# A change to a kernel

A Trainium2 kernel in Tile for eight cores. Each change is traced through the code before it is run; then its result is given, and at the end why.

## The inputs

From the reference program:

~~~python
kernel_name = 'mk_adaln_d1_jaxref_r4_60af2d'
~~~

The reference program's inputs, by name, type and shape, before any split over the cores:

~~~text
L0_attn_x: bfloat16 [4, 2048, 256]
L0_attn_Wq: bfloat16 [256, 256]
L0_attn_Wk: bfloat16 [256, 256]
L0_attn_Wv: bfloat16 [256, 256]
L0_attn_Wo: bfloat16 [256, 256]
L0_attn_bo: bfloat16 [256]
L0_attn_proj: bfloat16 [16, 64, 16]
L0_ffn_router_prob: bfloat16 [4, 512, 4]
L0_ffn_norm_w: bfloat16 [256]
L0_ffn_norm_b: bfloat16 [256]
L0_ffn_q_w: bfloat16 [256, 256]
L0_ffn_q_b: bfloat16 [256]
L0_ffn_k_w: bfloat16 [256, 256]
L0_ffn_k_b: bfloat16 [256]
L0_ffn_v_w: bfloat16 [256, 256]
L0_ffn_v_b: bfloat16 [256]
L0_ffn_o_w: bfloat16 [256, 256]
L0_ffn_o_b: bfloat16 [256]
L0_c: bfloat16 [4, 256]
L0_wmod: bfloat16 [256, 1536]
~~~

## The kernel

This version passes the check below.

~~~python
import numpy as np
import ml_dtypes
import concourse.bass as bass
from concourse import mybir
from concourse.libnrt import (
    TRN2_NUM_CORES_PER_NODE,
    PhysicalAddress,
    get_dma_mask_from_physical,
    logical_to_physical_core_id,
)
BF = mybir.dt.bfloat16
F32 = mybir.dt.float32
ALU = mybir.AluOpType
ACTF = mybir.ActivationFunctionType
AX = mybir.AxisListType
ET = mybir.EngineType
GAMMA = 0.7
DEN_MAX = 1.0e36
RDEN_MAX = 1.4e32
EPS_F = 1e-6
EPS_LN = 1e-5
QBLOCKS = [(0, 512), (512, 256), (768, 128), (896, 128)]
def input_shard_spec():
    return {
        "L0_attn_x": (("core_a", "core_b"), "hbm", None),
        "L0_c": (("core_a", "core_b"), None),
    }
def _const_bf16():
    ident = np.eye(128, dtype=np.float32)
    ind = np.zeros((128, 1024), np.float32)
    for h in range(16):
        ind[h, h * 64:(h + 1) * 64] = -1.0
        ind[16 + h, h * 64:(h + 1) * 64] = -1.0
    ind8 = np.zeros((128, 8), np.float32)
    for h in range(8):
        ind8[h * 16:(h + 1) * 16, h] = 0.5
    m2 = np.zeros((128, 34), np.float32)
    m2[0:64, 0:16] = 1.0
    m2[64:128, 16:32] = 1.0
    m2[0:64, 32] = 1.0
    m2[64:128, 33] = 1.0
    return np.concatenate([ident, ind, ind8, m2], axis=1).astype(ml_dtypes.bfloat16)
def _const_f32():
    p = np.arange(128)
    out = np.zeros((8, 128, 15 + 512), np.float32)
    within = np.where(p < 32, p, np.where((p >= 64) & (p < 96), p - 32, 10000))
    main = (within < 64)
    for r in range(8):
        for seg in range(2):
            m = 256 >> (2 * (r % 2) + seg)
            for c in range(2):
                out[r, :, seg * 2 + c] = (c * 128 + p) < m
            for pair in range(4):
                out[r, :, 4 + seg * 4 + pair] = (pair * 64 + within) < m
            out[r, :, 15 + seg * 256:15 + (seg + 1) * 256] = (np.arange(256) < m)[None, :]
        out[r, :, 12] = main
        out[r, :, 13] = np.where(main, -3.0e38, 0.0)
        out[r, :, 14] = np.where(main, GAMMA, -2.0 * GAMMA)
    return out
def _phys(rank_logical, node_id_4):
    return logical_to_physical_core_id(rank_logical, node_id_4, trn_type="TRN2")
def _engines(src, dst, count):
    free = get_dma_mask_from_physical(src, dst)
    mine = [e for e in range(16) if free >> e & 1][:count]
    return sum(1 << e for e in mine), len(mine)
def kernel(tc, ins, outs):
    nc = tc.nc
    out = outs[0]
    node = TRN2_NUM_CORES_PER_NODE
    cb_t = nc.inline_tensor(_const_bf16(), name="cst_b")
    cf_t = nc.inline_tensor(_const_f32(), name="cst_f")
    IN = {k.replace("L0_", ""): v for k, v in ins.items()}
    NB = len(QBLOCKS)
    with (
        tc.sbuf_pool(name="sb", bufs=1) as sb,
        tc.sbuf_pool(name="wk", bufs=2) as wk,
        tc.psum_pool(name="ps", bufs=2) as ps,
    ):
        KVloc = sb.tile([128, 8, 33], F32, name="KVloc")
        KVrem = sb.tile([128, 8, 33], F32, name="KVrem")
        KL = [sb.tile([128, 4, 512], BF, name=f"KL{g}") for g in range(2)]
        KR = [sb.tile([128, 4, 512], BF, name=f"KR{g}") for g in range(2)]
        VL = [sb.tile([128, 4, 8, 64], BF, name=f"VL{g}") for g in range(2)]
        VR = [sb.tile([128, 4, 8, 64], BF, name=f"VR{g}") for g in range(2)]
        OUTS = [sb.tile([128, n // 128, 256], BF, name=f"OUT{j}") for j, (_, n) in enumerate(QBLOCKS)]
        OREC = [nc.dram_tensor(f"orec{j}", [8, n // 128, 128, 256], BF) for j, (_, n) in enumerate(QBLOCKS)]
        coll = tc.collective(
            replica_groups=[list(range(8))],
            shared_outs=[KVrem[:]] + [t[:] for t in KR + VR + OREC],
            sems=3 + NB,
        )
        with coll as cc:
            s_kv, s_g0, s_g1 = cc.sems[:3]
            s_out = cc.sems[3:]
            def big(name="big"):
                return ps.tile([128, 1024], F32, tag="big", name=name)
            def mm(name="mm"):
                return ps.tile([128, 512], F32, tag="mm", name=name)
            def mmb(name="mmb"):
                return ps.tile([128, 512], BF, tag="mm", name=name)
            def acc(name="acc"):
                return ps.tile([128, 512], F32, tag="acc", name=name)
            nc.scalar.preload_act_table_set("natural_log_exp_and_others")
            X = sb.tile([128, 8, 256], BF, name="X")
            xv = IN["attn_x"][0].rearrange("(t p) d -> p t d", p=128)
            CBI = sb.tile([128, 128], BF, name="CBI")
            CB = sb.tile([128, 1066], BF, name="CB")
            CF = sb.tile([128, 527], F32, name="CF")
            WN = {}
            def load_w(eng, key):
                t = sb.tile([128, 2, 256], BF, name="wn_" + key)
                eng.dma_start(out=t[:], in_=IN[key].rearrange("(c p) d -> p c d", p=128))
                WN[key] = t
            nc.sync.dma_start(out=X[:, 0:4, :], in_=xv[:, 0:4, :])
            cT = sb.tile([128, 2], BF, name="cT")
            nc.scalar.dma_start(out=cT[:], in_=IN["c"][0].rearrange("(k p) -> p k", p=128))
            nc.scalar.dma_start(out=X[:, 4:8, :], in_=xv[:, 4:8, :])
            nc.sync.dma_start(out=CBI[:], in_=cb_t[:, 0:128])
            load_w(nc.sync, "attn_Wk")
            WM = sb.tile([128, 2, 1536], BF, name="WM")
            wmv = IN["wmod"].rearrange("(k p) n -> p k n", p=128)
            PJ = sb.tile([128, 8, 16], BF, name="PJ")
            nc.scalar.dma_start(
                out=PJ[:],
                in_=IN["attn_proj"].rearrange("h m d -> (h m) d").rearrange("(j p) d -> p j d", p=128),
            )
            nc.sync.dma_start(out=WM[:, :, 0:512], in_=wmv[:, :, 0:512])
            nc.sync.dma_start(out=CB[:], in_=cb_t[:, 128:1194])
            load_w(nc.sync, "attn_Wv")
            load_w(nc.sync, "attn_Wq")
            nc.sync.dma_start(out=WM[:, :, 512:1536], in_=wmv[:, :, 512:1536])
            load_w(nc.sync, "attn_Wo")
            pid = nc.sync.partition_id()
            nc.sync.dma_start(out=CF[:], in_=cf_t[bass.ds(pid, 1), :, :].rearrange("o p f -> (o p) f"))
            BO = sb.tile([128, 256], BF, name="BO")
            OB = sb.tile([128, 256], BF, name="OB")
            nc.sync.dma_start(out=BO[:], in_=IN["attn_bo"][:].unsqueeze(0).to_broadcast([128, 256]))
            NWC = sb.tile([128, 2], BF, name="NWC")
            NBC = sb.tile([128, 2], BF, name="NBC")
            nc.sync.dma_start(out=NWC[:], in_=IN["ffn_norm_w"].rearrange("(k p) -> p k", p=128))
            nc.sync.dma_start(out=NBC[:], in_=IN["ffn_norm_b"].rearrange("(k p) -> p k", p=128))
            for key in ("ffn_k_w", "ffn_q_w", "ffn_v_w", "ffn_o_w"):
                load_w(nc.sync, key)
            nc.sync.dma_start(out=OB[:], in_=IN["ffn_o_b"][:].unsqueeze(0).to_broadcast([128, 256]))
            QBb = sb.tile([128, 4], BF, name="QBb")
            VBb = sb.tile([128, 4], BF, name="VBb")
            nc.gpsimd.memset(VBb[:], 0.0)
            qbv = IN["ffn_q_b"].rearrange("(r a d) -> a d r", a=2, d=32)
            vbv = IN["ffn_v_b"].rearrange("(r a d) -> a d r", a=2, d=32)
            for a in range(2):
                for du in range(2):
                    nc.sync.dma_start(out=QBb[a * 64 + du * 32:a * 64 + du * 32 + 32, :], in_=qbv[a])
                nc.sync.dma_start(out=VBb[a * 64:a * 64 + 32, :], in_=vbv[a])
            ident = CBI[:]
            IND = CB[:, 0:1024]
            IND8 = CB[:, 1024:1032]
            M2 = CB[:, 1032:1066]
            qlim = CF[:, 13:14]
            coef = CF[:, 14:15]
            PJN = sb.tile([128, 2, 4, 128], BF, name="PJN")
            nc.vector.memset(PJN[:], 0.0)
            epsT = sb.tile([128, 1], F32, name="epsT")
            nc.vector.memset(epsT[:], EPS_LN)
            ones_b = sb.tile([128, 128], BF, name="ones_b")
            nc.gpsimd.memset(ones_b[:], 1.0)
            ST = {}
            for nm in ("K", "Q"):
                ST[nm] = sb.tile([128, 1024], BF, name="ST" + nm)
                nc.vector.memset(ST[nm][:], 0.0)
            V1 = sb.tile([128, 8, 8, 33], BF, name="V1")
            nc.gpsimd.memset(V1[:, :, :, 32:33], 1.0)
            PJv = PJ[:].rearrange("p (c j) d -> p c j d", c=2)
            for j in range(4):
                for a in range(2):
                    nc.gpsimd.tensor_copy(
                        out=PJN[a * 64:a * 64 + 64, :, j, (2 * j + a) * 16:(2 * j + a) * 16 + 16],
                        in_=PJv[a * 64:a * 64 + 64, :, j, :],
                    )
            e0 = sb.tile([128, 2], F32, name="e0")
            sil = sb.tile([128, 2], BF, name="sil")
            nc.scalar.activation(e0[:], cT[:], ACTF.Exp, scale=-1.0)
            nc.vector.tensor_scalar(e0[:], e0[:], 1.0, None, ALU.add)
            nc.vector.reciprocal(e0[:], e0[:])
            nc.vector.tensor_tensor(sil[:], cT[:], e0[:], ALU.mult)
            WT = {}
            def wtrans(key):
                tp = mmb("tr_w")
                for ic in range(2):
                    for oc in range(2):
                        nc.tensor.transpose(
                            tp[:, ic * 256 + oc * 128:ic * 256 + (oc + 1) * 128],
                            WN[key][:, oc, ic * 128:(ic + 1) * 128], ident,
                        )
                return tp
            def wplain(key):
                tp = wtrans(key)
                t = sb.tile([128, 2, 256], BF, name="wt_" + key)
                nc.scalar.copy(t[:].rearrange("p a b -> p (a b)"), tp[:])
                WT[key] = t
            st6 = sb.tile([128, 8, 6], F32, name="st6")
            mv = sb.tile([128, 8, 2], F32, name="mv")
            rs = sb.tile([128, 8], F32, name="rs")
            xh = sb.tile([128, 8, 256], BF, name="xh", tag="xh")
            hT = [sb.tile([128, 1024], BF, name=f"hT{c}") for c in range(2)]
            def rstd(dst, var):
                nc.scalar.activation(dst, var, ACTF.Ln, bias=epsT[:])
                nc.scalar.activation(dst, dst, ACTF.Exp, scale=-0.5)
            MC = sb.tile([128, 4], F32, name="MC")
            def mod_cols():
                mc = mm("modc")
                for i in range(4):
                    for k in range(2):
                        nc.tensor.matmul(
                            mc[:, i:i + 1], WM[:, k, i * 128:(i + 1) * 128], sil[:, k:k + 1],
                            start=(k == 0), stop=(k == 1),
                        )
                nc.vector.tensor_copy(out=MC[:, 0:2], in_=mc[:, 0:2])
                nc.vector.tensor_scalar(MC[:, 2:4], mc[:, 2:4], 1.0, None, ALU.add)
            def ln1(g):
                for t in range(4 * g, 4 * g + 4):
                    nc.vector.bn_stats(st6[:, t, :], X[:, t, :])
                    nc.vector.bn_aggr(mv[:, t, :], st6[:, t, :])
                rstd(rs[:, 4 * g:4 * g + 4], mv[:, 4 * g:4 * g + 4, 1])
                for t in range(4 * g, 4 * g + 4):
                    nc.vector.tensor_scalar(
                        xh[:, t, :], X[:, t, :], mv[:, t, 0:1], rs[:, t:t + 1], ALU.subtract, ALU.mult
                    )
                if g == 0:
                    mod_cols()
                for c in range(2):
                    tp = mmb("tr_h")
                    for i in range(4):
                        nc.tensor.transpose(
                            tp[:, i * 128:(i + 1) * 128], xh[:, 4 * g + i, c * 128:(c + 1) * 128], ident
                        )
                    nc.scalar.activation(
                        hT[c][:, g * 512:(g + 1) * 512], tp[:], ACTF.Identity,
                        bias=MC[:, c:c + 1], scale=MC[:, 2 + c:3 + c],
                    )
            wplain("attn_Wk")
            ln1(0)
            ln1(1)
            PD = [sb.tile([128, 512], BF, name=f"PD{c}") for c in range(2)]
            for c in range(2):
                tp = mmb("tr_p")
                for j in range(4):
                    nc.tensor.transpose(tp[:, j * 128:(j + 1) * 128], PJN[:, c, j, :], ident)
                nc.scalar.copy(PD[c][:], tp[:])
            MX = {n: sb.tile([128, 8, 16], F32, name="MX" + n) for n in "KQ"}
            FT = {n: [sb.tile([128, 1024], BF, name=f"FT{n}{c}") for c in range(2)] for n in "KQ"}
            SQ = {n: [sb.tile([128, 1024], BF, name=f"SQ{n}{c}", tag=f"SQ{c}") for c in range(2)] for n in "KQ"}
            NN = {n: sb.tile([128, 8, 16], F32, name="NN" + n) for n in "KQ"}
            def proj_T(n, g):
                w = WT["attn_W" + n.lower()]
                sl = slice(g * 512, (g + 1) * 512)
                for c in range(2):
                    p = acc("pT") if n == "K" else mm("pT")
                    for ic in range(2):
                        nc.tensor.matmul(
                            p[:], w[:, ic, c * 128:(c + 1) * 128], hT[ic][:, sl],
                            start=(ic == 0), stop=(ic == 1),
                        )
                    nc.scalar.activation(FT[n][c][:, sl], p[:], ACTF.Copy, scale=0.25)
                    if n == "K":
                        nc.gpsimd.tensor_tensor(SQ[n][c][:, sl], FT[n][c][:, sl], FT[n][c][:, sl], ALU.mult)
                    else:
                        nc.scalar.activation(SQ[n][c][:, sl], p[:], ACTF.Square, scale=0.25)
                nn = mm("nn")
                for i in range(4):
                    t = 4 * g + i
                    for c in range(2):
                        nc.tensor.matmul(
                            nn[:, i * 16 + c * 8:i * 16 + c * 8 + 8],
                            SQ[n][c][:, t * 128:(t + 1) * 128], IND8, start=True, stop=True,
                        )
                nc.scalar.copy(NN[n][:, 4 * g:4 * g + 4, :], nn[:, 0:64].rearrange("p (t h) -> p t h", h=16))
            def pass1(n, t):
                b = big("xw1")
                for c in range(2):
                    nc.tensor.matmul(
                        b[:, c * 512:(c + 1) * 512], FT[n][c][:, t * 128:(t + 1) * 128], PD[c][:],
                        start=True, stop=True,
                    )
                nc.vector.tensor_reduce(
                    MX[n][:, t, :], b[:].rearrange("p (h m) -> p h m", m=64), AX.X, ALU.max
                )
            def shift(n, g):
                sh = wk.tile([128, 4, 16], F32, name="sh")
                shb = wk.tile([128, 4, 32], BF, name="shb")
                nc.gpsimd.tensor_tensor(
                    sh[:], MX[n][:, 4 * g:4 * g + 4, :], NN[n][:, 4 * g:4 * g + 4, :], ALU.add
                )
                nc.gpsimd.tensor_copy(out=shb[:, :, 0:16], in_=sh[:])
                nc.gpsimd.tensor_tensor(shb[:, :, 16:32], sh[:], shb[:, :, 0:16], ALU.subtract)
                tp = mmb("tr_s")
                for i in range(4):
                    nc.tensor.transpose(tp[0:32, i * 128:(i + 1) * 128], shb[:, i, :], ident)
                nc.scalar.copy(ST[n][0:32, g * 512:(g + 1) * 512], tp[0:32, :])
            def vproj(t2):
                p = mm("vp")
                for u in range(2):
                    t = 2 * t2 + u
                    for ic in range(2):
                        nc.tensor.matmul(
                            p[:, u * 256:(u + 1) * 256], hT[ic][:, t * 128:(t + 1) * 128], WT["attn_Wv"][:, ic, :],
                            start=(ic == 0), stop=(ic == 1),
                        )
                nc.scalar.copy(
                    V1[:, 2 * t2:2 * t2 + 2, :, 0:32], p[:].rearrange("p (t r d) -> p t r d", t=2, d=32)
                )
            def pass2K(t):
                b = big("xw2")
                for c in range(2):
                    nc.tensor.matmul(
                        b[:, c * 512:(c + 1) * 512], FT["K"][c][:, t * 128:(t + 1) * 128], PD[c][:],
                        start=True, stop=False,
                    )
                    nc.tensor.matmul(
                        b[:, c * 512:(c + 1) * 512], ST["K"][:, t * 128:(t + 1) * 128],
                        IND[:, c * 512:(c + 1) * 512], start=False, stop=True,
                    )
                ek = wk.tile([128, 1024], BF, name="ek")
                nc.scalar.activation(ek[:], b[:], ACTF.Exp)
                for p in range(8):
                    nc.tensor.matmul(
                        kvacc[:, p * 33:p * 33 + 33], ek[:, p * 128:(p + 1) * 128], V1[:, t, p, :],
                        start=(t == 0 and p == 0), stop=(t == 7 and p == 7), skip_group_check=True,
                    )
            silb = sb.tile([128, 2, 128], BF, name="silb")
            for k in range(2):
                nc.vector.tensor_copy(out=silb[:, k, :], in_=sil[:, k:k + 1].to_broadcast([128, 128]))
            MR = sb.tile([128, 4, 256], F32, name="MR")
            for s in range(2):
                mr = mm("modr")
                for k in range(2):
                    nc.tensor.matmul(
                        mr[:], silb[:, k, :], WM[:, k, 512 + s * 512:1024 + s * 512],
                        start=(k == 0), stop=(k == 1),
                    )
                nc.scalar.copy(MR[:, 2 * s:2 * s + 2, :].rearrange("p a b -> p (a b)"), mr[:])
            SBr = MR[:, 1, :]
            CB1 = sb.tile([128, 256], F32, name="CB1")
            nc.vector.tensor_scalar(CB1[:], MR[:, 2, :], 1.0, None, ALU.add)
            def clamp(i, name, eng):
                dst = sb.tile([128, 256], F32, name=name)
                sg = wk.tile([128, 256], F32, name="sg", bufs=1)
                ab = wk.tile([128, 256], F32, name="ab", bufs=1)
                eng.tensor_scalar(sg[:], MR[:, i, :], 0.0, 2.0, ALU.is_ge, ALU.mult)
                eng.tensor_scalar(sg[:], sg[:], -1.0, None, ALU.add)
                eng.tensor_tensor(ab[:], sg[:], MR[:, i, :], ALU.mult)
                eng.tensor_scalar(ab[:], ab[:], 0.25, None, ALU.max)
                eng.tensor_tensor(dst[:], sg[:], ab[:], ALU.mult)
                return dst
            GA = clamp(0, "GA", nc.vector)
            BOG = sb.tile([128, 256], F32, name="BOG")
            nc.gpsimd.tensor_tensor(BOG[:], BO[:], GA[:], ALU.mult)
            X1 = sb.tile([128, 8, 256], F32, name="X1")
            for t in range(8):
                nc.gpsimd.tensor_tensor(X1[:, t, :], X[:, t, :], BOG[:], ALU.add)
            proj_T("K", 0)
            for t in range(4):
                pass1("K", t)
            shift("K", 0)
            proj_T("K", 1)
            for t in range(4, 8):
                pass1("K", t)
            shift("K", 1)
            wplain("attn_Wv")
            vproj(0)
            vproj(1)
            kvacc = acc("kvacc")
            for t in range(4):
                pass2K(t)
            vproj(2)
            vproj(3)
            for t in range(4, 8):
                pass2K(t)
            wplain("attn_Wq")
            proj_T("Q", 0)
            for t in range(4):
                pass1("Q", t)
            shift("Q", 0)
            vs = acc("vs")
            for t in range(8):
                nc.tensor.matmul(
                    vs[:, 0:264], ones_b[:], V1[:, t, :, :].rearrange("p a b -> p (a b)"),
                    start=(t == 0), stop=(t == 7),
                )
            kvf = KVloc[:].rearrange("p a b -> p (a b)")
            nc.vector.tensor_scalar(kvf, vs[:, 0:264], EPS_F, None, ALU.mult)
            nc.vector.tensor_tensor(kvf, kvf, kvacc[:, 0:264], ALU.add)
            NE = 16
            def pair_send(transfers, sem):
                for arm in tc.SwitchCoreId([ET.Pool], n=4 * node):
                    lg = arm.logical
                    base = lg - lg % 8
                    me = arm.pa.phys
                    dst = _phys(base + ((lg % 8) ^ 1), arm.node_id_4)
                    mask, cnt = _engines(me, dst, NE)
                    assert cnt == NE, cnt
                    pa = PhysicalAddress.from_phys(dst)
                    for o, i in transfers:
                        cc.remote_dma(o, i, remote_sem=sem, pid=pa.pnc, routing_id=pa.rid, dma_engine_mask=mask)
            pair_send([(KVrem[:], KVloc[:])], s_kv)
            cc.wait_inc(s_kv, NE, acquire=[KVrem[:]])
            EQ = sb.tile([128, 8, 1024], BF, name="EQ", tag="EQ")
            def pass2Q(g):
                sl = slice(g * 512, (g + 1) * 512)
                for p2 in range(4):
                    b = big("xwq")
                    for i in range(2):
                        p = 2 * p2 + i
                        c = p // 4
                        nc.tensor.matmul(
                            b[:, i * 512:(i + 1) * 512], PD[c][:, (p % 4) * 128:(p % 4 + 1) * 128],
                            FT["Q"][c][:, sl], start=True, stop=False,
                        )
                        nc.tensor.matmul(
                            b[:, i * 512:(i + 1) * 512], IND[:, p * 128:(p + 1) * 128],
                            ST["Q"][:, sl], start=False, stop=True,
                        )
                    nc.scalar.activation(
                        EQ[:, 2 * p2:2 * p2 + 2, sl], b[:].rearrange("p (a b) -> p a b", a=2), ACTF.Exp
                    )
            for g in range(2):
                nc.gpsimd.memset(VL[g][:, :, :, 32:64], 1.0)
            pass2Q(0)
            WOG = sb.tile([128, 2, 256], BF, name="WOG")
            tp = wtrans("attn_Wo")
            for ic in range(2):
                nc.vector.tensor_tensor(WOG[:, ic, :], tp[:, ic * 256:(ic + 1) * 256], GA[:], ALU.mult)
            NWM = sb.tile([128, 4], F32, name="NWM")
            NBM = sb.tile([128, 4], F32, name="NBM")
            nwf = sb.tile([128, 2], F32, name="nwf")
            nc.vector.tensor_copy(out=nwf[:], in_=NWC[:])
            for s in range(2):
                nc.vector.tensor_tensor(NWM[:, 2 * s:2 * s + 2], NWC[:], CF[:, 2 * s:2 * s + 2], ALU.mult)
                nc.vector.tensor_tensor(NBM[:, 2 * s:2 * s + 2], NBC[:], CF[:, 2 * s:2 * s + 2], ALU.mult)
            QB = sb.tile([128, 4], F32, name="QB")
            nc.vector.tensor_copy(out=QB[:], in_=QBb[:])
            WD = {}
            for key in ("ffn_k_w", "ffn_q_w"):
                tp = wtrans(key)
                t = sb.tile([128, 2, 512], BF, name="wd_" + key)
                tv = t[:].rearrange("p c (a u d) -> p (c a) u d", u=2, d=32)
                src = tp[:].rearrange("p (a d) -> p a d", d=32)
                nc.scalar.copy(tv[:, :, 0, :], src)
                nc.vector.tensor_copy(out=tv[:, :, 1, :], in_=src)
                WD[key] = t
            wplain("ffn_v_w")
            KW2 = sb.tile([128, 2, 512], BF, name="KW2", tag="kw2")
            for ic in range(2):
                nc.scalar.activation(
                    KW2[:, ic, :], WD["ffn_k_w"][:, ic, :], ACTF.Square, scale=nwf[:, ic:ic + 1]
                )
            sgp = mm("sig")
            for p in range(4):
                for ic in range(2):
                    nc.tensor.matmul(
                        sgp[:, p:p + 1], KW2[:, ic, p * 128:(p + 1) * 128], ones_b[:, 0:1],
                        start=(ic == 0), stop=(ic == 1),
                    )
            KBI = sb.tile([128, 4], F32, name="KBI")
            nc.vector.tensor_scalar(KBI[:], sgp[:, 0:4], 1e-30, None, ALU.add)
            nc.scalar.activation(KBI[:], KBI[:], ACTF.Ln)
            nc.scalar.activation(KBI[:], KBI[:], ACTF.Exp, scale=0.5)
            nc.vector.tensor_scalar(KBI[:], KBI[:], coef, None, ALU.mult)
            nc.vector.memset(WD["ffn_k_w"][:].rearrange("p c (a u d) -> p (c a) u d", u=2, d=32)[:, :, 1, :], 0.0)
            KVB = sb.tile([128, 8, 34], BF, name="KVB")
            KVE = sb.tile([128, 8, 34], BF, name="KVE")
            nc.vector.tensor_tensor(KVloc[:], KVloc[:], KVrem[:], ALU.add)
            nc.vector.tensor_tensor(
                KVB[:, :, 0:32], KVloc[:, :, 0:32], M2[:, 0:32].unsqueeze(1).to_broadcast([128, 8, 32]), ALU.mult
            )
            nc.vector.tensor_tensor(
                KVB[:, :, 32:34], KVloc[:, :, 32:33].to_broadcast([128, 8, 2]),
                M2[:, 32:34].unsqueeze(1).to_broadcast([128, 8, 2]), ALU.mult,
            )
            nc.vector.tensor_scalar(
                KVE[:].rearrange("p a b -> p (a b)"), KVB[:].rearrange("p a b -> p (a b)"), EPS_F, None, ALU.mult
            )
            H2 = sb.tile([128, 8, 256], F32, name="H2")
            Y2 = sb.tile([128, 8, 256], BF, name="Y2", tag="xh")
            sa1 = sb.tile([128, 8, 6], F32, name="sa1")
            ma1 = sb.tile([128, 8, 2], F32, name="ma1")
            ra1 = sb.tile([128, 8], F32, name="ra1")
            sa2 = sb.tile([128, 8, 6], F32, name="sa2")
            ma2 = sb.tile([128, 8, 2], F32, name="ma2")
            ra2 = sb.tile([128, 8], F32, name="ra2")
            XN = [[sb.tile([128, 512], BF, name=f"XN{g}{c}") for c in range(2)] for g in range(2)]
            QA = sb.tile([128, 4, 1024], BF, name="QA")
            def attn1(t):
                a = acc("nd") if t < 4 else mm("nd")
                for p in range(8):
                    nc.tensor.matmul(
                        a[:, p * 34:(p + 1) * 34], EQ[:, p, t * 128:(t + 1) * 128], KVB[:, p, :],
                        start=(p == 0), stop=False, skip_group_check=True,
                    )
                nc.tensor.matmul(
                    a[:, 0:272], ones_b[:], KVE[:].rearrange("p a b -> p (a b)"),
                    start=False, stop=True, skip_group_check=True,
                )
                av = a[:, 0:272].rearrange("p (r f) -> p r f", f=34)
                dn = wk.tile([128, 8, 2], F32, name="dn")
                nc.vector.tensor_scalar(dn[:], av[:, :, 32:34], 64.0 * EPS_F, None, ALU.add)
                nc.vector.reciprocal(dn[:], dn[:])
                at = wk.tile([128, 256], BF, name="at")
                nc.vector.tensor_tensor(
                    at[:].rearrange("p (r a d) -> p r a d", a=2, d=16),
                    av[:, :, 0:32].rearrange("p r (a d) -> p r a d", a=2),
                    dn[:].unsqueeze(3).to_broadcast([128, 8, 2, 16]), ALU.mult,
                )
                tp = mmb("tr_a")
                for c in range(2):
                    nc.tensor.transpose(tp[:, c * 128:(c + 1) * 128], at[:, c * 128:(c + 1) * 128], ident)
                aT = wk.tile([128, 256], BF, name="aT")
                nc.scalar.copy(aT[:], tp[:, 0:256])
                wo = mm("wo")
                for c in range(2):
                    nc.tensor.matmul(
                        wo[:, 0:256], aT[:, c * 128:(c + 1) * 128], WOG[:, c, :], start=(c == 0), stop=(c == 1)
                    )
                nc.vector.tensor_tensor(X1[:, t, :], wo[:, 0:256], X1[:, t, :], ALU.add)
                nc.vector.bn_stats(sa1[:, t, :], X1[:, t, :])
                nc.vector.bn_aggr(ma1[:, t, :], sa1[:, t, :])
                rstd(ra1[:, t:t + 1], ma1[:, t, 1:2])
                nc.vector.scalar_tensor_tensor(
                    H2[:, t, :], X1[:, t, :], ma1[:, t, 0:1], CB1[:], ALU.subtract, ALU.mult
                )
                nc.vector.scalar_tensor_tensor(
                    H2[:, t, :], H2[:, t, :], ra1[:, t:t + 1], SBr, ALU.mult, ALU.add
                )
                nc.vector.bn_stats(sa2[:, t, :], H2[:, t, :])
                nc.vector.bn_aggr(ma2[:, t, :], sa2[:, t, :])
                rstd(ra2[:, t:t + 1], ma2[:, t, 1:2])
                nc.vector.tensor_scalar(
                    Y2[:, t, :], H2[:, t, :], ma2[:, t, 0:1], ra2[:, t:t + 1], ALU.subtract, ALU.mult
                )
            def qkv(g):
                for c in range(2):
                    tp = mmb("tr_y")
                    for i in range(4):
                        nc.tensor.transpose(
                            tp[:, i * 128:(i + 1) * 128], Y2[:, 4 * g + i, c * 128:(c + 1) * 128], ident
                        )
                    if g == 0 and c == 0:
                        nc.scalar.activation(
                            XN[g][c][:], tp[:], ACTF.Identity,
                            bias=NBM[:, 2 * g + c:2 * g + c + 1], scale=NWM[:, 2 * g + c:2 * g + c + 1],
                        )
                    else:
                        nc.vector.tensor_scalar(
                            XN[g][c][:], tp[:], NWM[:, 2 * g + c:2 * g + c + 1],
                            NBM[:, 2 * g + c:2 * g + c + 1], ALU.mult, ALU.add,
                        )
                def kq(p):
                    if g == 0:
                        b = big("qk")
                        m = [b[:, 0:512], b[:, 512:1024]]
                    else:
                        m = [mm("qk1")[:], mm("qk2")[:]]
                    for i, key in enumerate(("ffn_k_w", "ffn_q_w")):
                        for ic in range(2):
                            nc.tensor.matmul(
                                m[i], WD[key][:, ic, p * 128:(p + 1) * 128], XN[g][ic][:],
                                start=(ic == 0), stop=(ic == 1),
                            )
                    if g == 0:
                        nc.scalar.activation(KL[g][:, p, :], m[0], ACTF.Identity, bias=KBI[:, p:p + 1])
                    else:
                        nc.vector.tensor_scalar(KL[g][:, p, :], m[0], KBI[:, p:p + 1], None, ALU.add)
                    nc.vector.tensor_scalar(QA[:, p, g * 512:(g + 1) * 512], m[1], QB[:, p:p + 1], qlim, ALU.add, ALU.max)
                def vv(i):
                    m = mm("v2")
                    for ic in range(2):
                        nc.tensor.matmul(
                            m[:, 0:256], XN[g][ic][:, i * 128:(i + 1) * 128], WT["ffn_v_w"][:, ic, :],
                            start=(ic == 0), stop=(ic == 1),
                        )
                    src = m[:, 0:256].rearrange("p (h d) -> p h d", d=32)
                    if g == 0:
                        nc.scalar.copy(VL[g][:, i, :, 0:32], src)
                    else:
                        nc.vector.tensor_copy(out=VL[g][:, i, :, 0:32], in_=src)
                for p in range(4):
                    kq(p)
                    vv(p)
                pair_send([(KR[g][:], KL[g][:]), (VR[g][:], VL[g][:])], (s_g0, s_g1)[g])
                cc.wait_inc((s_g0, s_g1)[g], 2 * NE, acquire=[KR[g][:], VR[g][:]])
            for t in range(4):
                attn1(t)
            proj_T("Q", 1)
            for t in range(4, 8):
                pass1("Q", t)
            shift("Q", 1)
            pass2Q(1)
            qkv(0)
            for t in range(4, 8):
                attn1(t)
            qkv(1)
            OT = sb.tile([128, 4, 1024], BF, name="OT")
            PART = [sb.tile([128, 512], F32, name=f"PART{p}") for p in range(4)]
            OWS = []
            RC = []
            FLG = [sb.tile([128, 8 * (NB - 1)], F32, name="FLG0"), sb.tile([128, 8], F32, name="FLG1")]
            for t in FLG:
                nc.gpsimd.memset(t[:], 1.0)
            def out_weights():
                late = sb.tile([128, 1], BF, name="late")
                gate = nc.gpsimd.tensor_copy(out=late[:], in_=QA[:, 3, 1023:1024])
                with tc.issue_after(gate.ins):
                    nc.gpsimd.memset(OT[:], 0.0)
                    out_weights_body()
            def out_weights_body():
                GB = clamp(3, "GB", nc.gpsimd)
                GBM = [sb.tile([128, 256], F32, name=f"GBM{s}") for s in range(2)]
                for s in range(2):
                    nc.gpsimd.tensor_tensor(GBM[s][:], GB[:], CF[:, 15 + s * 256:15 + (s + 1) * 256], ALU.mult)
                    OWS.append(sb.tile([128, 4, 256], BF, name=f"OWS{s}"))
                    RC.append(sb.tile([128, 256], F32, name=f"RC{s}"))
                OWN = sb.tile([128, 2, 512], BF, name="OWN", tag="kw2")
                nc.gpsimd.memset(OWN[:], 0.0)
                nc.gpsimd.tensor_copy(
                    out=OWN[:].rearrange("p c (a u d) -> p (c a) u d", u=2, d=32)[:, :, 0, :],
                    in_=WN["ffn_o_w"][:].rearrange("p c (a d) -> p (c a) d", d=32),
                )
                for p2 in range(2):
                    tp = mmb("tr_o")
                    for i in range(2):
                        for oc in range(2):
                            nc.tensor.transpose(
                                tp[:, i * 256 + oc * 128:i * 256 + (oc + 1) * 128],
                                OWN[:, oc, (2 * p2 + i) * 128:(2 * p2 + i + 1) * 128], ident,
                            )
                    for i in range(2):
                        for s in range(2):
                            p = 2 * p2 + i
                            nc.vector.scalar_tensor_tensor(
                                OWS[s][:, p, :], tp[:, i * 256:(i + 1) * 256],
                                CF[:, 4 + s * 4 + p:5 + s * 4 + p], GBM[s][:], ALU.mult, ALU.mult,
                            )
                VBB = sb.tile([128, 4, 128], BF, name="VBB")
                for p in range(4):
                    nc.gpsimd.tensor_copy(out=VBB[:, p, :], in_=VBb[:, p:p + 1].to_broadcast([128, 128]))
                for s in range(2):
                    rp = mm("rc")
                    for p in range(4):
                        nc.tensor.matmul(
                            rp[:, 0:256], VBB[:, p, :], OWS[s][:, p, :], start=(p == 0), stop=(p == 3)
                        )
                    nc.gpsimd.tensor_tensor(RC[s][:], OB[:], GBM[s][:], ALU.mult)
                    nc.vector.tensor_tensor(RC[s][:], RC[s][:], rp[:, 0:256], ALU.add)
                for t in range(8):
                    nc.gpsimd.tensor_tensor(H2[:, t, :], H2[:, t, :], GB[:], ALU.mult)
                    nc.gpsimd.tensor_tensor(X1[:, t, :], X1[:, t, :], H2[:, t, :], ALU.add)
                    nc.gpsimd.tensor_tensor(X1[:, t, :], X1[:, t, :], RC[t // 4][:], ALU.add)
            LOC0 = [(0, 0, i) for i in range(4)]
            REM0 = [(1, 0, i) for i in range(4)]
            LATE = [(0, 1, i) for i in range(4)] + [(1, 1, i) for i in range(4)]
            steps = []
            def add_steps(j, p, kbs, first, last, kind):
                n = QBLOCKS[j][1]
                m = 512 // n
                for i in range(0, len(kbs), m):
                    steps.append(
                        dict(j=j, p=p, kbs=kbs[i:i + m], start=first and i == 0,
                             stop=last and i + m >= len(kbs), kind=kind)
                    )
            for p in (0, 2):
                add_steps(0, p, LOC0, True, False, 0)
                add_steps(0, p + 1, LOC0, True, False, 0)
                add_steps(0, p, REM0, False, True, 0)
                add_steps(0, p + 1, REM0, False, True, 0)
            for p in range(4):
                add_steps(0, p, LATE, True, True, 1)
            for j in range(1, NB):
                for p in range(4):
                    add_steps(j, p, LOC0 + REM0 + LATE, True, True, 2)
            accs = {}
            def emit_qk(st):
                j, p, n = st["j"], st["p"], QBLOCKS[st["j"]][1]
                q0 = QBLOCKS[j][0]
                qs = slice(q0, q0 + n)
                b = big("sc")
                for i, (rem, kg, kk) in enumerate(st["kbs"]):
                    Ks = (KL, KR)[rem][kg]
                    for ab in range(2):
                        rows = slice(ab * 64, ab * 64 + 64)
                        nc.tensor.matmul(
                            b[:, ab * 512 + i * n:ab * 512 + (i + 1) * n], Ks[rows, p, kk * 128:(kk + 1) * 128],
                            QA[rows, p, qs], start=True, stop=True, skip_group_check=True,
                        )
                st["b"] = b
            def emit_exp(st):
                P = wk.tile([128, 1024], BF, name="P", bufs=3)
                nc.scalar.activation(P[:], st["b"][:], ACTF.Exp, scale=0.0625)
                st["P"] = P
            def emit_pv(st):
                j, p, n = st["j"], st["p"], QBLOCKS[st["j"]][1]
                if st["start"]:
                    accs[p] = acc("pv")
                a = accs[p]
                for i, (rem, kg, kk) in enumerate(st["kbs"]):
                    Vs = (VL, VR)[rem][kg]
                    for ab in range(2):
                        nc.tensor.matmul(
                            a[ab * 64:ab * 64 + 64, 0:n], Vs[:, kk, 2 * p + ab, :],
                            st["P"][:, ab * 512 + i * n:ab * 512 + (i + 1) * n],
                            start=st["start"] and i == 0, stop=st["stop"] and i == len(st["kbs"]) - 1,
                            skip_group_check=True,
                        )
                if not st["stop"]:
                    return
                if st["kind"] == 0:
                    nc.vector.tensor_copy(out=PART[p][:], in_=a[:])
                    return
                if st["kind"] == 1:
                    nc.vector.tensor_tensor(PART[p][:], PART[p][:], a[:], ALU.add)
                    a = PART[p]
                R = wk.tile([128, 512], F32, name="R")
                nc.vector.reciprocal(R[:, 0:n], a[:, 0:n])
                for ab in range(2):
                    o = ab * 64
                    nc.vector.tensor_tensor(
                        OT[o:o + 32, p, QBLOCKS[j][0]:QBLOCKS[j][0] + n], a[o:o + 32, 0:n], R[o + 32:o + 64, 0:n], ALU.mult
                    )
                fl = FLG[0][:, 8 * j:8 * j + 8] if j < NB - 1 else FLG[1][:]
                for ab in range(2):
                    rr = slice(ab * 64 + 32, ab * 64 + 64)
                    nc.vector.tensor_reduce(fl[rr, p:p + 1], a[rr, 0:n], AX.X, ALU.max)
                    nc.vector.tensor_reduce(fl[rr, 4 + p:5 + p], R[rr, 0:n], AX.X, ALU.max)
            def check_range(fl):
                m = fl.shape[-1]
                ok = wk.tile([128, m], F32, name="ok")
                fv = fl[:].rearrange("p (j u e) -> p j u e", u=2, e=4)
                ov = ok[:].rearrange("p (j u e) -> p j u e", u=2, e=4)
                nc.vector.tensor_scalar(ov[:, :, 0, :], fv[:, :, 0, :], DEN_MAX, None, ALU.is_lt)
                nc.vector.tensor_scalar(ov[:, :, 1, :], fv[:, :, 1, :], RDEN_MAX, None, ALU.is_lt)
                okm = wk.tile([128, 1], BF, name="okm")
                nc.vector.tensor_reduce(okm[:], ok[:], AX.X, ALU.min)
                cnt = mm("cnt")
                nc.tensor.matmul(cnt[0:1, 0:1], okm[:], ones_b[:, 0:1], start=True, stop=True)
                bad = wk.tile([128, 1], mybir.dt.int32, name="bad")
                nc.vector.tensor_scalar(bad[0:1, :], cnt[0:1, 0:1], 127.5, None, ALU.is_lt)
                return bad
            def redo_if(bad, blocks):
                FBE = [ET.PE, ET.Activation, ET.DVE]
                if len(blocks) > 1:
                    FBE += [ET.Pool, ET.SP]
                rv = nc.values_load(
                    bad[0:1, 0:1], engines=FBE, min_val=0, max_val=1,
                    skip_runtime_bounds_check_because="the value is the result of a comparison",
                )
                with tc.If(rv > 0):
                    q1 = QBLOCKS[blocks[-1]][0] + QBLOCKS[blocks[-1]][1]
                    t0, t1 = QBLOCKS[blocks[0]][0] // 128, q1 // 128
                    if t1 - t0 == 1:
                        for p in range(4):
                            true_max(t0 * 128, p, nc.vector)
                    else:
                        with tc.For_i(t0, t1) as i:
                            with tc.For_i(0, 4) as p:
                                true_max(i * 128, p, nc.gpsimd)
                    for j in blocks:
                        out_rows(j)
            def true_max(q0, p, eng):
                vd = KD[:, 2048:3072].rearrange("p (w k a d) -> p w k a d", w=4, k=4, a=2)
                eng.tensor_copy(out=KD[:, 3072:3200].unsqueeze(1), in_=QA[:, bass.ds(p, 1), bass.ds(q0, 128)])
                for u, (Ks, Vs) in enumerate(((KL, VL), (KR, VR))):
                    for kg in range(2):
                        w = 2 * u + kg
                        eng.tensor_copy(
                            out=KD[:, w * 512:(w + 1) * 512].unsqueeze(1), in_=Ks[kg][:, bass.ds(p, 1), :]
                        )
                        eng.tensor_copy(out=vd[:, w, :, :, :], in_=Vs[kg][:, :, bass.ds(2 * p, 2), 0:32])
                for ab in range(2):
                    rows = slice(ab * 64, ab * 64 + 32)
                    mx = wk.tile([128, 4], F32, name="mx")
                    sc = []
                    for u in range(2):
                        b = big("tsc")
                        sc.append(b)
                        for kg in range(2):
                            nc.tensor.matmul(
                                b[:, kg * 512:(kg + 1) * 512], KD[rows, 3072:3200], KD[rows, (2 * u + kg) * 512:(2 * u + kg + 1) * 512],
                                start=True, stop=True,
                            )
                        nc.vector.tensor_reduce(mx[:, u:u + 1], b[:], AX.X, ALU.max)
                    nc.vector.tensor_tensor(mx[:, 2:3], mx[:, 0:1], mx[:, 1:2], ALU.max)
                    nc.vector.tensor_scalar(mx[:, 3:4], mx[:, 2:3], -0.0625, None, ALU.mult)
                    dd = wk.tile([128, 3], F32, name="dd")
                    Pt = []
                    for u in range(2):
                        P = wk.tile([128, 1024], BF, name="P", bufs=3)
                        Pt.append(P)
                        nc.scalar.activation(
                            P[:], sc[u][:], ACTF.Exp, bias=mx[:, 3:4], scale=0.0625,
                            accum_out=dd[:, u:u + 1],
                        )
                    nc.vector.tensor_tensor(dd[:, 2:3], dd[:, 0:1], dd[:, 1:2], ALU.add)
                    nc.vector.reciprocal(dd[:, 2:3], dd[:, 2:3])
                    o = acc("to")
                    ob = o[ab * 64:ab * 64 + 32, 0:128]
                    for u in range(2):
                        nc.vector.tensor_scalar(Pt[u][:], Pt[u][:], dd[:, 2:3], None, ALU.mult)
                        PT = wk.tile([128, 1024], BF, name="ek")
                        for kg in range(2):
                            tp = mmb("tpp")
                            for kk in range(4):
                                c0 = kg * 512 + kk * 128
                                nc.tensor.transpose(
                                    tp[:, kk * 128:(kk + 1) * 128], Pt[u][:, c0:c0 + 128], ident
                                )
                            nc.vector.tensor_copy(out=PT[:, kg * 512:(kg + 1) * 512], in_=tp[:])
                            for kk in range(4):
                                c0 = kg * 512 + kk * 128
                                nc.tensor.matmul(
                                    ob, vd[:, 2 * u + kg, kk, ab, :], PT[:, c0:c0 + 128],
                                    start=(u == 0 and kg == 0 and kk == 0),
                                    stop=(u == 1 and kg == 1 and kk == 3), skip_group_check=True,
                                )
                    nc.vector.tensor_copy(
                        out=OT[ab * 64:ab * 64 + 32, bass.ds(p, 1), bass.ds(q0, 128)], in_=ob.unsqueeze(1)
                    )
            def out_rows(j):
                q0, n = QBLOCKS[j]
                g = q0 // 512
                for i in range(n // 128):
                    m = mm("op")
                    for p in range(4):
                        nc.tensor.matmul(
                            m[:, 0:256], OT[:, p, q0 + i * 128:q0 + (i + 1) * 128], OWS[g][:, p, :],
                            start=(p == 0), stop=(p == 3),
                        )
                    nc.vector.tensor_tensor(OUTS[j][:, i, :], m[:, 0:256], X1[:, q0 // 128 + i, :], ALU.add)
            def send_block(j):
                q0, n = QBLOCKS[j]
                NEO = 16
                for arm in tc.SwitchCoreId([ET.Pool], n=4 * node):
                    lg = arm.logical
                    r = lg % 8
                    dst = _phys(lg - r, arm.node_id_4)
                    if r == 0:
                        total = sum(
                            _engines(_phys(lg + s, arm.node_id_4), dst, NEO)[1] for s in range(1, 8)
                        )
                        cc.wait_inc(s_out[j], total, acquire=[OREC[j][:]])
                        continue
                    mask, cnt = _engines(arm.pa.phys, dst, NEO)
                    pa = PhysicalAddress.from_phys(dst)
                    cc.remote_dma(
                        OREC[j][r].rearrange("t p d -> p t d"), OUTS[j][:], remote_sem=s_out[j],
                        pid=pa.pnc, routing_id=pa.rid, dma_engine_mask=mask,
                    )
                ov = out.rearrange("b (u s) d -> (b u) s d", u=2)[:, q0:q0 + n, :]
                for arm in tc.SwitchCoreId([ET.SP], n=4 * node):
                    if arm.logical % 8 != 0:
                        continue
                    nc.sync.dma_start(out=ov[0].rearrange("(t p) d -> p t d", p=128), in_=OUTS[j][:])
                    nc.sync.dma_start(
                        out=ov[1:8], in_=OREC[j][1:8].rearrange("r t p d -> r (t p) d")
                    )
            KD = sb.tile([128, 8192], BF, name="KD", tag="EQ")
            last = [i for i, st in enumerate(steps) if st["j"] == NB - 1]
            cut = last[len(last) // 2]
            bads = []
            for lo, hi in ((0, cut), (cut, len(steps))):
                for i in range(lo, lo + 2):
                    emit_qk(steps[i])
                for i in range(lo, hi):
                    st = steps[i]
                    emit_exp(st)
                    if i + 2 < hi:
                        emit_qk(steps[i + 2])
                    emit_pv(st)
                    if st["stop"] and st["kind"] and st["p"] == 3:
                        out_rows(st["j"])
                        if st["j"] >= NB - 2:
                            bads.append(check_range(FLG[st["j"] - NB + 2]))
                    if i == 16:
                        out_weights()
                    if i == cut + 2:
                        for j in range(NB - 1):
                            send_block(j)
                if lo == 0:
                    redo_if(bads[0], range(NB - 1))
                else:
                    redo_if(bads[1], [NB - 1])
                    send_block(NB - 1)
~~~

## The check

Each version is built for the chip and then run in the instruction-level simulator with its race detector on. The run must end, and the outputs must be finite and agree with the reference within bounds. A version can fail by a data race, a semaphore race, a deadlock, NaN or inf, wrong values, a read of memory that it has not written, or a refusal by the build. The simulator fills memory that was never written with NaN and refuses most reads of bytes that still belong to an earlier tile. Tile gives a tile its slot at its first write; tiles of one tag take their slots in the order in which the code first writes them, while other ready work may be reordered; a deadlock over slots is found when the kernel is built.

## Change 1, to the kernel above

~~~diff
--- before.py
+++ after.py
@@ -464,8 +464,14 @@
             nc.vector.tensor_scalar(KBI[:], sgp[:, 0:4], 1e-30, None, ALU.add)
             nc.scalar.activation(KBI[:], KBI[:], ACTF.Ln)
             nc.scalar.activation(KBI[:], KBI[:], ACTF.Exp, scale=0.5)
-            nc.vector.tensor_scalar(KBI[:], KBI[:], coef, None, ALU.mult)
             nc.vector.memset(WD["ffn_k_w"][:].rearrange("p c (a u d) -> p (c a) u d", u=2, d=32)[:, :, 1, :], 0.0)
+            for p in range(4):
+                for ic in range(2):
+                    nc.tensor.matmul(
+                        sgp[:, 4 + p:5 + p], WD["ffn_k_w"][:, ic, p * 128:(p + 1) * 128], NBC[:, ic:ic + 1],
+                        start=(ic == 0), stop=(ic == 1),
+                    )
+            nc.vector.scalar_tensor_tensor(KBI[:], KBI[:], coef, sgp[:, 4:8], ALU.mult, ALU.subtract)
             KVB = sb.tile([128, 8, 34], BF, name="KVB")
             KVE = sb.tile([128, 8, 34], BF, name="KVE")
             nc.vector.tensor_tensor(KVloc[:], KVloc[:], KVrem[:], ALU.add)
@@ -764,6 +770,7 @@
                     for j in blocks:
                         out_rows(j)
             def true_max(q0, p, eng):
+                to = acc("to")
                 vd = KD[:, 2048:3072].rearrange("p (w k a d) -> p w k a d", w=4, k=4, a=2)
                 eng.tensor_copy(out=KD[:, 3072:3200].unsqueeze(1), in_=QA[:, bass.ds(p, 1), bass.ds(q0, 128)])
                 for u, (Ks, Vs) in enumerate(((KL, VL), (KR, VR))):
@@ -799,8 +806,7 @@
                         )
                     nc.vector.tensor_tensor(dd[:, 2:3], dd[:, 0:1], dd[:, 1:2], ALU.add)
                     nc.vector.reciprocal(dd[:, 2:3], dd[:, 2:3])
-                    o = acc("to")
-                    ob = o[ab * 64:ab * 64 + 32, 0:128]
+                    ob = to[ab * 64:ab * 64 + 32, 0:128]
                     for u in range(2):
                         nc.vector.tensor_scalar(Pt[u][:], Pt[u][:], dd[:, 2:3], None, ALU.mult)
                         PT = wk.tile([128, 1024], BF, name="ek")
@@ -862,7 +868,7 @@
                     )
             KD = sb.tile([128, 8192], BF, name="KD", tag="EQ")
             last = [i for i, st in enumerate(steps) if st["j"] == NB - 1]
-            cut = last[len(last) // 2]
+            cut = last[6]
             bads = []
             for lo, hi in ((0, cut), (cut, len(steps))):
                 for i in range(lo, lo + 2):
~~~

### Trace

1. The diff, in order.
 - Hunk 1 removes `KBI = KBI * coef`. It adds eight matmuls into `sgp[:, 4:8]` (tag "mm", one PSUM bank) after the `WD["ffn_k_w"]` memset, then a `scalar_tensor_tensor` giving `KBI*coef - sgp[:, 4:8]`.
 - Hunk 2 allocates one `to = acc("to")` at the head of `true_max`.
 - Hunk 3 drops the `acc("to")` made per `ab`; `ob` becomes a slice of the shared tile.
 - Hunk 4 moves `cut` from `last[len(last) // 2]` to `last[6]`.

2. Operands of hunk 1. The stationary operand is `WD["ffn_k_w"][:, ic, p*128:(p+1)*128]`, bf16 [128,128] in SBUF. The moving operand is `NBC[:, ic:ic+1]`, bf16 [128,1]. The output is fp32 [128,1] in PSUM. `NBC` is written by the DMA from `ffn_norm_b` as `"(k p) -> p k"`. `wtrans` puts input channel ic*128+partition on the partitions, so the contraction index agrees. The vector instruction takes KBI and the [128,1] scalar `coef` from SBUF and one tensor from PSUM; the Trainium skill on PSUM allows at most one PSUM tensor input on VectorE, and there is exactly one. All start at partition 0.

3. Written bits in the `sgp` bank. The first loop ran p=0..3 into columns 0..3. In the new loop p=0, ic=0 has `start=True`, which clears the bits of the whole 2 KiB bank. Does that spoil columns 0..3? The bits are cleared, not the data, and no later matmul adds to those columns. Within the new loop, p=0 finishes ic=1 on column 4 before p=1 clears the bits again; the last pair writes column 7 and closes. Each group is complete before the next clear, so every column holds its two-term sum.

4. Engine order in that bank. VectorE reads `sgp[:, 0:4]` in the `1e-30` add, and TensorE then writes the same bank. Both accesses go through one tile, so Tile orders them by bank. The new matmuls also read WD after the memset, and the memset itself follows the Square activations that read WD into KW2. The final vector read of columns 4..7 follows the matmuls through the tile. No pair is left unordered.

5. Slot life. Tag "mm" has two slots. `sgp` now lives until the new vector instruction. Can that starve the chain that frees it? The chain is add, Ln, Exp, memset, eight matmuls and the subtract; none of these needs another mm tile. The next mm tiles in code order come from `attn1(0)`, which do not feed the chain. The slot is always released.

6. Meaning of the subtraction. After the memset the u=1 columns of WD are zero, so rows 32..63 and 96..127 subtract zero. Main rows subtract Wk·b. Does this alter attention? KBI is added to KL for every key, in g=0 and in g=1, and the peer computes the same KBI because weights, `NBC` and CF columns 13 and 14 do not depend on the rank. The score of a query changes by -q·(Wk b), the same for all 2048 keys, even though NBM is masked differently per segment. Numerator and denominator scale by one factor, and it cancels in `a * R`.

7. Range. The shift changes the exponent by q·(Wk b)/16. The denominators are still watched by FLG against `DEN_MAX` and `RDEN_MAX`, and a flagged block is recomputed with the true maximum, which uses the same shifted keys and the same invariance. The values of `ffn_norm_b` are not printed, so its size is an open remainder; the guard covers a moderate one.

8. Hunk 4 by hand. Block j=3 has n=128 and m=512//128=4. There are 16 key blocks, hence 4 steps per p and 16 steps in all. `last[0..3]` is p=0, `last[4..7]` is p=1. The old cut was `last[8]`, the start of p=2. The new cut is the third step of p=1, so `accs[1]` has its first two steps before `redo_if(bads[0], ...)` and its last two after it. Does the second half restart the sum? `start=first and i == 0` is true only at `last[4]`; `last[6]` and `last[7]` have `start=False`, and `accs[p]` still names the same tile. The sum continues.

9. Slots of tag "acc" while the branch runs. Two slots: `accs[1]` is open in one; `accs[0]` has had all its vector reads in code before the branch, so it frees the other. Inside the first branch `true_max` occurs once in the source body, within two `For_i`. With hunk 2 it makes one `to` per body, which takes the free slot. It is released after the last copy for ab=1. Then `accs[2]` after the branch takes that slot, and `accs[3]` takes the slot that `accs[1]` leaves. No circular wait arises. PSUM stays at 4+2+2 banks.

10. Could the branch damage the open sum? Inside it TensorE writes `tsc` (tag big), `tpp` (tag mm), `op` (tag mm) and `to`. None of these is the bank of `accs[1]`, and a clear reaches only its own bank. Bits and data of `accs[1]` survive whether or not the branch is taken.

11. The shared `to`. For ab=0 the output is partitions 0..31, for ab=1 partitions 64..95, each with one start at u=0, kg=0, kk=0. The Trainium skill on PSUM gives the clearing as per bank and written quadrant, so the ab=1 clear leaves quadrant 0 alone; Tile also orders the ab=0 copy against the ab=1 matmuls. Each copy to OT reads only partitions written in that trip.

12. Other carriers across the new cut. `if i + 2 < hi` stops the prefetch at `last[5]`, and the second range reissues `emit_qk` for `last[6]` and `last[7]`, so every `big` and `P` tile is used on its own side. `bads[0]` comes from j=2, p=3, before `last[0]`. `send_block` fires at cut+2 = `last[8]`, after the branch and inside the second range. After the memset, the FLG1 columns for p=1 are written only at `last[7]`. The second branch calls `true_max` four times, when all pv sums are finished, so each `to` finds a slot.

13. Weighing. The riskiest new access is the accumulation into `accs[1]` at `last[6]`, after a branch that uses the same tag; the single `to` tile and `start=False` close it. The second is the subtraction in KBI, closed by invariance over keys. No fault stands, so a pass is forecast, with some doubt left for a tile open across a branch and for the unprinted size of `ffn_norm_b`.

Verdict before the run: it passes the check (chance of passing: 84 in 100).

### Result

The version passed the check.

## Why change 1 passed

A near version deadlocked:

~~~text
concourse.bass_interp.DeadlockException: Deadlock detected!
Tile to_5342 (needed by I-5290, BassTileConditionalBlock from kernel.py::760) is waiting for a slot of tag 'acc' of pool 'ps' (bufs=2); only 1 of that tag's slots is held (by pv_5264), but this control-flow block can't start until as many are free as its body uses.
If the tiles on a line above must be live at the same time, raise bufs= for their tag or give some of them another tag.
Core 0, ins I-5495, InstMatmult from kernel.py::695 deadlocked waiting for instruction I-5394, InstMatmult from kernel.py::790 to start in instruction I-5495
[cut]
~~~

From that version to this one:

~~~diff
--- before.py
+++ after.py
@@ -771,4 +771,5 @@
                         out_rows(j)
             def true_max(q0, p, eng):
+                to = acc("to")
                 vd = KD[:, 2048:3072].rearrange("p (w k a d) -> p w k a d", w=4, k=4, a=2)
                 eng.tensor_copy(out=KD[:, 3072:3200].unsqueeze(1), in_=QA[:, bass.ds(p, 1), bass.ds(q0, 128)])
@@ -806,6 +807,5 @@
                     nc.vector.tensor_tensor(dd[:, 2:3], dd[:, 0:1], dd[:, 1:2], ALU.add)
                     nc.vector.reciprocal(dd[:, 2:3], dd[:, 2:3])
-                    o = acc("to")
-                    ob = o[ab * 64:ab * 64 + 32, 0:128]
+                    ob = to[ab * 64:ab * 64 + 32, 0:128]
                     for u in range(2):
                         nc.vector.tensor_scalar(Pt[u][:], Pt[u][:], dd[:, 2:3], None, ALU.mult)
~~~

With `cut = last[6]`, the redo block stands between the second and third steps of p=1 in the last query block, so the tile in `accs[1]` is still accumulating: `last[6]` and `last[7]` add to it with `start=False`. It holds one of the two slots of tag 'acc'. The message states the rule: a control-flow block cannot start until as many slots are free as its body uses.

The line that keeps this right is `to = acc("to")` at the head of `true_max`. Both trips over `ab` use that one tile through `ob = to[ab * 64:ab * 64 + 32, 0:128]`, so the body traced inside the two `For_i` loops asks for one slot, and one is free.

The near version has `o = acc("to")` inside `for ab in range(2)`, so its body makes two such tiles. Its message reports a `to` tile waiting, one slot held by a `pv` tile, and a block that cannot start. The `pv` tile can only be released after matmuls that come after the block in the code and need `emit_qk` tiles of tag 'big', which come in tag order behind the block's `tsc` tiles, so the two wait on each other. Those matmuls are the `emit_pv` ones of `last[6]` and `last[7]`. The message itself names two other matmuls, at kernel.py::695 and kernel.py::790; counted from the hunk header that puts `out_rows(j)` at line 771, they are the one in `emit_qk`, which waits, and the `tsc` one in `true_max`, which cannot start.

On a chip. No chip run of this version is shown, and a pass in the simulator leaves that open.

The trace in hindsight. The forecast was right. Step 9 decided it: one open sum, one `to` per body, two slots. Step 8's count holds: 16 steps in block j=3, the cut at the third step of p=1. Step 12 says "The second branch calls `true_max` four times, when all pv sums are finished", which also holds, since `t1 - t0 == 1` there. Step 9 did not state that the whole body's slots must be free before the block starts; its count nevertheless satisfies that rule. The result settles, for the slots and for the paths that the run took, the doubt about a tile open across a branch and, for the check's inputs, the doubt about the size of `ffn_norm_b`.

To carry over. When a cut moves a control-flow block into the middle of an accumulation, count the slots of each tag held open across it by tiles that its body does not use, and the slots of that tag its body uses; together they must fit `bufs`. A body may make more tiles than that when nothing is held across it: the second redo block makes four `to` tiles with two slots, and this version passed.
